# A change to a kernel

A Trainium2 kernel in Tile. Each change is traced through the code before it is run; then its result is given, and at the end why.

## The kernel

This version passes the check below.

~~~python
from contextlib import ExitStack
import concourse.bass as bass
import concourse.tile as tile
from concourse import mybir
from concourse.masks import make_identity
from concourse._compat import with_exitstack
F32 = mybir.dt.float32
BF16 = mybir.dt.bfloat16
F32R = mybir.dt.float32r
AF = mybir.ActivationFunctionType
ALU = mybir.AluOpType
AX = mybir.AxisListType
P = 128
N_HEADS = 32
GROUP = 64
LN_EPS = 1e-5
RMS_EPS = 2.0**-23
MASKED = -3.0e38
@with_exitstack
def macaron_block(
    ctx: ExitStack,
    tc: tile.TileContext,
    x: bass.AP,
    wq_t: bass.AP,
    wk_t: bass.AP,
    wv_t: bass.AP,
    wo_t: bass.AP,
    w_gate_up: bass.AP,
    w_proj: bass.AP,
    out: bass.AP,
):
    nc = tc.nc
    B, T, D = x.shape
    FF = w_proj.shape[1]
    TB, DC, FC = T // P, D // P, FF // P
    DK = D // N_HEADS
    NG = P // 32
    const = ctx.enter_context(tc.tile_pool(name="const", bufs=1))
    small = ctx.enter_context(tc.tile_pool(name="small", bufs=4))
    dram = ctx.enter_context(tc.tile_pool(name="dram", bufs=1, space=bass.MemoryType.DRAM))
    ps_acc = ctx.enter_context(tc.tile_pool(name="ps_acc", bufs=4, space=bass.MemoryType.PSUM))
    ps_mm = ctx.enter_context(tc.tile_pool(name="ps_mm", bufs=2, space=bass.MemoryType.PSUM))
    ps_tr = ctx.enter_context(tc.tile_pool(name="ps_tr", bufs=2, space=bass.MemoryType.PSUM))
    ident = const.tile([P, P], F32, name="ident")
    make_identity(nc, ident)
    ident16 = const.tile([P, P], BF16, name="ident16")
    nc.vector.tensor_copy(ident16, ident)
    ones = const.tile([P, 1], F32, name="ones")
    nc.vector.memset(ones, 1.0)
    mhalf = const.tile([P, TB], F32, name="mhalf")
    nc.vector.memset(mhalf, -0.5)
    scale = 1.0 / float(DK) ** 0.5
    keep0 = const.tile([P, 1], F32, name="keep0")
    keep1 = const.tile([P, 1], F32, name="keep1")
    nc.vector.memset(keep0, 0.0)
    nc.vector.memset(keep1, scale)
    for g in range(NG):
        nc.vector.memset(keep0[32 * g : 32 * g + DK], scale)
        nc.vector.memset(keep1[32 * g : 32 * g + DK], 0.0)
    window = const.tile([P, 2 * P], F32, name="window")
    nc.gpsimd.memset(window, 0.0)
    nc.gpsimd.affine_select(
        out=window, in_=window, compare_op=ALU.is_ge, fill=MASKED,
        base=P, pattern=[[-1, 2 * P]], channel_multiplier=1,
    )
    nc.gpsimd.affine_select(
        out=window, in_=window, compare_op=ALU.is_ge, fill=MASKED,
        base=0, pattern=[[1, 2 * P]], channel_multiplier=-1,
    )
    rows_a = [dram.tile([P, TB, D], F32, name=f"rows_a{b}") for b in range(B)]
    rows_b = [dram.tile([P, TB, D], F32, name=f"rows_b{b}") for b in range(B)]
    wgu_kept = [dram.tile([P, 2 * DC, P], F32, name=f"wgu_kept{c}") for c in range(FC)]
    wp_kept = [dram.tile([P, 2, D], F32, name=f"wp_kept{u}") for u in range(FC // 2)]
    def tokens(hbm, b):
        return hbm[b].rearrange("(t p) d -> p t d", p=P)
    def quantise(stage, src, dst, blocks, name):
        n0, n1 = src.shape[1], src.shape[2]
        ng = n0 * n1 // GROUP
        wf = stage.tile([P, n0, n1], F32, tag="wf", name=f"wf_{name}")
        nc.sync.dma_start(wf, src)
        wb = stage.tile([P, n0, n1], BF16, tag="wb", name=f"wb_{name}")
        nc.scalar.copy(wb, wf)
        def grouped(t):
            return t.rearrange("p a b -> p (a b)").rearrange("p (g e) -> p g e", e=GROUP)
        def spread(t):
            return t.unsqueeze(2).to_broadcast([P, ng, GROUP])
        ssum = small.tile([P, ng], F32, tag="q_sum", name=f"qsum_{name}")
        nc.vector.tensor_reduce(ssum, grouped(wb), AX.X, ALU.add, apply_absolute_value=True)
        sc = small.tile([P, ng], BF16, tag="q_sc", name=f"qsc_{name}")
        nc.vector.tensor_scalar(sc, ssum, 1.0 / GROUP, 1e-8, ALU.mult, ALU.max)
        hi = small.tile([P, ng], F32, tag="q_hi", name=f"qhi_{name}")
        lo = small.tile([P, ng], F32, tag="q_lo", name=f"qlo_{name}")
        nc.vector.tensor_scalar(hi, sc, 257.0 / 512.0, None, ALU.mult)
        nc.vector.tensor_scalar(lo, sc, -257.0 / 512.0, None, ALU.mult)
        above = stage.tile([P, n0, n1], BF16, tag="q_above", name=f"qa_{name}")
        below = stage.tile([P, n0, n1], BF16, tag="q_below", name=f"qb_{name}")
        nc.vector.tensor_tensor(grouped(above), grouped(wb), spread(hi), ALU.is_gt)
        nc.vector.tensor_tensor(grouped(below), grouped(wb), spread(lo), ALU.is_lt)
        nc.gpsimd.tensor_tensor(above, above, below, ALU.subtract)
        what = stage.tile([P, n0, n1], BF16, tag="q_what", name=f"qw_{name}")
        nc.gpsimd.tensor_tensor(grouped(what), grouped(above), spread(sc), ALU.mult)
        diff, wt = below, above
        nc.vector.tensor_tensor(diff, what, wb, ALU.subtract)
        nc.vector.tensor_tensor(wt, wb, diff, ALU.add)
        pt = ps_tr.tile([P, len(blocks), P], BF16, tag="tr", name=f"ptq_{name}")
        for n, (i, k) in enumerate(blocks):
            nc.tensor.transpose(pt[:, n, :], wt[:, i, k * P : (k + 1) * P], ident16)
        nc.scalar.copy(dst, pt)
    def quantise_gate_up(stage, wgu, c):
        src = w_gate_up.rearrange("(i c p) d -> c p i d", i=2, p=P)[c]
        blocks = [(i, k) for i in range(2) for k in range(DC)]
        quantise(stage, src, wgu[c], blocks, f"gu{c}")
        nc.sync.dma_start(wgu_kept[c], wgu[c].bitcast(F32))
    def quantise_proj(stage, wp, u):
        src = w_proj.rearrange("(i p) h -> p i h", p=P)[:, :, 2 * P * u : 2 * P * (u + 1)]
        blocks = [(i, k) for k in range(2) for i in range(DC)]
        dst = wp[u].rearrange("p k (i d) -> p (k i) d", d=P)
        quantise(stage, src, dst, blocks, f"p{u}")
        nc.sync.dma_start(wp_kept[u], wp[u].bitcast(F32))
    def inv_sqrt(dst, src):
        nc.gpsimd.tensor_tensor(dst, src, mhalf, ALU.pow)
    def norm(work, xspool, xt, split, name):
        mv = small.tile([P, TB, 2], F32, tag="mv", name=f"mv_{name}")
        for t in range(TB):
            st = small.tile([P, 6], F32, tag="st", name=f"st_{name}_{t}")
            nc.vector.bn_stats(st, xt[:, t, :])
            nc.vector.bn_aggr(mv[:, t, :], st)
        var = small.tile([P, TB], F32, tag="var", name=f"var_{name}")
        nc.vector.tensor_scalar(var, mv[:, :, 1], LN_EPS, None, ALU.add)
        rstd = small.tile([P, TB], F32, tag="rstd", name=f"rstd_{name}")
        inv_sqrt(rstd, var)
        if split:
            xs = xspool.tile([P, 2, DC, T], F32R, tag="xs", name=f"xs_{name}")
        else:
            xs = xspool.tile([P, DC, T], F32, tag="xs", name=f"xs_{name}")
        for t in range(TB):
            xn = work.tile([P, D], F32, tag="w", name=f"xn_{name}_{t}")
            nc.vector.tensor_scalar(
                xn, xt[:, t, :], mv[:, t, 0:1], rstd[:, t : t + 1], ALU.subtract, ALU.mult
            )
            pt = ps_tr.tile([P, DC, P], F32, tag="tr", name=f"ptn_{name}_{t}")
            for c in range(DC):
                nc.tensor.transpose(pt[:, c, :], xn[:, c * P : (c + 1) * P], ident)
            cols = slice(t * P, (t + 1) * P)
            if split:
                nc.scalar.copy(xs[:, 0, :, cols], pt)
                nc.vector.tensor_tensor(
                    xs[:, 1, :, cols], pt, xs[:, 0, :, cols].bitcast(F32), ALU.subtract
                )
            else:
                nc.scalar.copy(xs[:, :, cols], pt)
        return xs
    LAG = 2
    def ffn(work, hpool, wgu, wp, xt, xs, name, chunk):
        ops = [ps_acc.tile([P, D], F32, tag="acc", name=f"o_{name}_{t}") for t in range(TB)]
        sumsq = work.tile([P, T], F32, tag="ss", name=f"ss_{name}", bufs=2)
        hs = {}
        for c in range(FC + LAG):
            chunk(c)
            if c < FC:
                gu = []
                for i in range(2):
                    ps = ps_mm.tile([P, T], F32, tag="mm", name=f"gu_{name}_{c}_{i}")
                    for k in range(DC):
                        for s in range(2):
                            nc.tensor.matmul(
                                ps, wgu[c][:, i * DC + k, :], xs[:, s, k, :],
                                start=(k == 0 and s == 0), stop=(k == DC - 1 and s == 1),
                            )
                    gu.append(ps)
                sg = work.tile([P, T], F32, tag="w", name=f"sg_{name}_{c}")
                nc.scalar.activation(sg, gu[0], AF.Silu)
                h = work.tile([P, T], F32, tag="w", name=f"h_{name}_{c}")
                nc.vector.tensor_tensor(h, gu[1], sg, ALU.mult)
                hs[c] = hpool.tile([P, 2, T], F32R, tag="hs", name=f"hs_{name}_{c}")
                nc.scalar.copy(hs[c][:, 0, :], h)
                nc.vector.tensor_tensor(
                    hs[c][:, 1, :], h, hs[c][:, 0, :].bitcast(F32), ALU.subtract
                )
                if c == 0:
                    nc.gpsimd.tensor_tensor(sumsq, h, h, ALU.mult)
                else:
                    sq = work.tile([P, T], F32, tag="w", name=f"sq_{name}_{c}")
                    nc.gpsimd.tensor_tensor(sq, h, h, ALU.mult)
                    nc.gpsimd.tensor_tensor(sumsq, sumsq, sq, ALU.add)
            if c >= LAG:
                e = c - LAG
                ht = hs.pop(e)
                for t in range(TB):
                    for s in range(2):
                        nc.tensor.matmul(
                            ops[t], ht[:, s, t * P : (t + 1) * P], wp[e // 2][:, e % 2, :],
                            start=(e == 0 and s == 0), stop=(e == FC - 1 and s == 1),
                        )
        ms = ps_mm.tile([P, TB], F32, tag="mm", name=f"ms_{name}")
        for t in range(TB):
            nc.tensor.matmul(
                ms[:, t : t + 1], sumsq[:, t * P : (t + 1) * P], ones, start=True, stop=True
            )
        var = small.tile([P, TB], F32, tag="var", name=f"var_{name}")
        nc.vector.tensor_scalar(var, ms, 1.0 / FF, RMS_EPS, ALU.mult, ALU.add)
        rms = small.tile([P, TB], F32, tag="rstd", name=f"rms_{name}")
        inv_sqrt(rms, var)
        half = small.tile([P, TB], F32, tag="half", name=f"half_{name}")
        nc.vector.tensor_scalar(half, rms, 0.5, None, ALU.mult)
        for t in range(TB):
            nc.vector.scalar_tensor_tensor(
                xt[:, t, :], ops[t], half[:, t : t + 1], xt[:, t, :], ALU.mult, ALU.add
            )
    def ffn_stage(kind, source, target, first):
        with ExitStack() as s:
            wpool = s.enter_context(tc.tile_pool(name=f"weights_{kind}", bufs=1))
            xpool = s.enter_context(tc.tile_pool(name=f"x_{kind}", bufs=2))
            xspool = s.enter_context(tc.tile_pool(name=f"xs_{kind}", bufs=2))
            hpool = s.enter_context(tc.tile_pool(name=f"h_{kind}", bufs=3))
            work = s.enter_context(tc.tile_pool(name=f"work_{kind}", bufs=8))
            wgu = [wpool.tile([P, 2 * DC, P], F32R, name=f"wgu_{kind}{c}") for c in range(FC)]
            wp = [wpool.tile([P, 2, D], F32R, name=f"wp_{kind}{u}") for u in range(FC // 2)]
            xts, xss = {}, {}
            def prepare(b):
                xts[b] = xpool.tile([P, TB, D], F32, tag="x", name=f"x_{kind}{b}")
                nc.sync.dma_start(xts[b], source(b))
                xss[b] = norm(work, xspool, xts[b], True, f"{kind}{b}")
            prepare(0)
            for b in range(B):
                with ExitStack() as own:
                    stage = None
                    if b == 0 and first:
                        stage = own.enter_context(tc.tile_pool(name="stage", bufs=2))
                    def chunk(c):
                        if b == 0 and c < FC:
                            if first:
                                quantise_gate_up(stage, wgu, c)
                                if c % 2 == 0:
                                    quantise_proj(stage, wp, c // 2)
                            else:
                                nc.sync.dma_start(wgu[c].bitcast(F32), wgu_kept[c])
                                if c % 2 == 0:
                                    nc.sync.dma_start(wp[c // 2].bitcast(F32), wp_kept[c // 2])
                        if c == FC // 2 and b + 1 < B:
                            prepare(b + 1)
                    ffn(work, hpool, wgu, wp, xts[b], xss.pop(b), f"{kind}{b}", chunk)
                nc.sync.dma_start(target(b), xts.pop(b))
    def attention(work, qkv, attn_w, xt, xs, b):
        q0 = qkv.tile([P, DC, T], F32, tag="q0", name=f"q0_{b}")
        q1 = qkv.tile([P, DC, T], F32, tag="q1", name=f"q1_{b}")
        kT = qkv.tile([P, DC, T], F32, tag="kT", name=f"kT_{b}")
        v = qkv.tile([P, TB, D], F32, tag="v", name=f"v_{b}")
        for j in range(DC):
            for w in ("wq", "wk"):
                ps = ps_mm.tile([P, T], F32, tag="mm", name=f"{w}_{b}_{j}")
                for k in range(DC):
                    nc.tensor.matmul(
                        ps, attn_w[w][:, k, j * P : (j + 1) * P], xs[:, k, :],
                        start=(k == 0), stop=(k == DC - 1),
                    )
                if w == "wq":
                    nc.scalar.activation(q0[:, j, :], ps, AF.Copy, scale=keep0)
                    nc.scalar.activation(q1[:, j, :], ps, AF.Copy, scale=keep1)
                else:
                    nc.vector.tensor_copy(kT[:, j, :], ps)
        for t in range(TB):
            ps = ps_mm.tile([P, D], F32, tag="mm", name=f"wv_{b}_{t}")
            for k in range(DC):
                nc.tensor.matmul(
                    ps, xs[:, k, t * P : (t + 1) * P], attn_w["wv"][:, k, :],
                    start=(k == 0), stop=(k == DC - 1),
                )
            nc.vector.tensor_copy(v[:, t, :], ps)
        for t in range(TB):
            n = 2 if t else 1
            keys = slice((t + 1 - n) * P, (t + 1) * P)
            mask = window[:, (2 - n) * P :]
            rows = slice(t * P, (t + 1) * P)
            low = small.tile([P, N_HEADS], F32, tag="low", name=f"low_{b}_{t}", bufs=2)
            den = small.tile([P, N_HEADS], F32, tag="den", name=f"den_{b}_{t}", bufs=2)
            av = ps_mm.tile([P, D], F32, tag="mm", name=f"av_{b}_{t}")
            def probabilities(j, g):
                r = slice(32 * g, 32 * g + 32)
                sc = ps_acc.tile([P, 2, n, P], F32, tag="acc", name=f"sc_{b}_{t}_{j}_{g}")
                neg = work.tile([P, 2, n, P], F32, tag="w", name=f"neg_{b}_{t}_{j}_{g}")
                pr = work.tile([P, 2, n, P], F32, tag="w", name=f"pr_{b}_{t}_{j}_{g}")
                for i, q in enumerate((q0, q1)):
                    nc.tensor.matmul(
                        sc[:, i].rearrange("p n c -> p (n c)"), q[r, j, rows], kT[r, j, keys],
                        start=True, stop=True,
                    )
                for i in range(2):
                    hd = 2 * (NG * j + g) + i
                    flat = neg[:, i].rearrange("p n c -> p (n c)")
                    nc.vector.tensor_tensor_reduce(
                        out=flat, in0=sc[:, i].rearrange("p n c -> p (n c)"), in1=mask,
                        scale=-1.0, scalar=3.4e38, op0=ALU.add, op1=ALU.min,
                        accum_out=low[:, hd : hd + 1],
                    )
                    nc.scalar.activation(
                        pr[:, i].rearrange("p n c -> p (n c)"), flat, AF.Exp,
                        bias=low[:, hd : hd + 1], scale=-1.0, accum_out=den[:, hd : hd + 1],
                    )
                return pr
            def weighted(j, g, pr):
                pt = ps_tr.tile([P, 2, n, P], F32, tag="tr", name=f"pt_{b}_{t}_{j}_{g}")
                for i in range(2):
                    for m in range(n):
                        nc.tensor.transpose(pt[:, i, m, :], pr[:, i, m, :], ident)
                pT = work.tile([P, 2, n, P], F32, tag="w", name=f"pT_{b}_{t}_{j}_{g}")
                if g == NG - 1:
                    nc.scalar.copy(pT, pt)
                else:
                    nc.vector.tensor_copy(pT, pt)
                for i in range(2):
                    cols = slice((2 * (NG * j + g) + i) * DK, (2 * (NG * j + g) + i + 1) * DK)
                    for m in range(n):
                        nc.tensor.matmul(
                            av[:, cols], pT[:, i, m, :], v[:, t + 1 - n + m, cols],
                            start=(m == 0), stop=(m == n - 1),
                        )
            waiting = []
            for j in range(DC):
                done, waiting = waiting, [(j, g, probabilities(j, g)) for g in range(NG)]
                for args in done:
                    weighted(*args)
            for args in waiting:
                weighted(*args)
            rden = small.tile([P, N_HEADS], F32, tag="rden", name=f"rden_{b}_{t}", bufs=2)
            nc.vector.reciprocal(rden, den)
            o = work.tile([P, D], F32, tag="w", name=f"o_{b}_{t}")
            nc.vector.tensor_tensor(
                o.rearrange("p (h d) -> p h d", d=DK), av.rearrange("p (h d) -> p h d", d=DK),
                rden.unsqueeze(2).to_broadcast([P, N_HEADS, DK]), ALU.mult,
            )
            pt = ps_tr.tile([P, DC, P], F32, tag="tr", name=f"pto_{b}_{t}")
            for c in range(DC):
                nc.tensor.transpose(pt[:, c, :], o[:, c * P : (c + 1) * P], ident)
            oT = work.tile([P, DC, P], F32, tag="w", name=f"oT_{b}_{t}")
            nc.scalar.copy(oT, pt)
            ps = ps_mm.tile([P, D], F32, tag="mm", name=f"wo_{b}_{t}")
            for c in range(DC):
                nc.tensor.matmul(
                    ps, oT[:, c, :], attn_w["wo"][:, c, :], start=(c == 0), stop=(c == DC - 1)
                )
            nc.vector.tensor_tensor(xt[:, t, :], ps, xt[:, t, :], ALU.add)
    def attention_stage():
        with ExitStack() as s:
            wpool = s.enter_context(tc.tile_pool(name="weights_b", bufs=1))
            xpool = s.enter_context(tc.tile_pool(name="x_b", bufs=2))
            xspool = s.enter_context(tc.tile_pool(name="xs_b", bufs=2))
            qkv = s.enter_context(tc.tile_pool(name="qkv", bufs=2))
            work = s.enter_context(tc.tile_pool(name="work_b", bufs=16))
            attn_w = {}
            for name, src in (("wq", wq_t), ("wk", wk_t), ("wv", wv_t), ("wo", wo_t)):
                attn_w[name] = wpool.tile([P, DC, D], F32, name=f"{name}_sb")
                nc.sync.dma_start(attn_w[name], src.rearrange("(c p) e -> p c e", p=P))
            xts, xss = {}, {}
            def prepare(b):
                xts[b] = xpool.tile([P, TB, D], F32, tag="x", name=f"x_b{b}")
                nc.sync.dma_start(xts[b], rows_a[b])
                xss[b] = norm(work, xspool, xts[b], False, f"b{b}")
            prepare(0)
            for b in range(B):
                if b + 1 < B:
                    prepare(b + 1)
                attention(work, qkv, attn_w, xts[b], xss.pop(b), b)
                nc.sync.dma_start(rows_b[b], xts.pop(b))
    ffn_stage("a", lambda b: tokens(x, b), lambda b: rows_a[b], True)
    attention_stage()
    ffn_stage("c", lambda b: rows_b[b], lambda b: tokens(out, b), False)
def kernel(L0_attn_x, L0_attn_Wq, L0_attn_Wk, L0_attn_Wv, L0_attn_Wo, L0_ffn_w_gate_up, L0_ffn_w_proj):
    import numpy as np
    import concourse.bacc as bacc
    from concourse.bass_utils import run_bass_kernel_spmd
    nc = bacc.Bacc("TRN2", target_bir_lowering=False, num_devices=1)
    arrays = {
        "x_dram": L0_attn_x,
        "wq_t_dram": np.asarray(L0_attn_Wq).T,
        "wk_t_dram": np.asarray(L0_attn_Wk).T,
        "wv_t_dram": np.asarray(L0_attn_Wv).T,
        "wo_t_dram": np.asarray(L0_attn_Wo).T,
        "w_gate_up_dram": L0_ffn_w_gate_up,
        "w_proj_dram": L0_ffn_w_proj,
    }
    arrays = {name: np.ascontiguousarray(a) for name, a in arrays.items()}
    args = [
        nc.dram_tensor(name, a.shape, mybir.dt.from_np(a.dtype), kind="ExternalInput").ap()
        for name, a in arrays.items()
    ]
    args.append(nc.dram_tensor("out_dram", arrays["x_dram"].shape, F32, kind="ExternalOutput").ap())
    with tile.TileContext(nc) as tc:
        macaron_block(tc, *args)
    r = run_bass_kernel_spmd(nc, [arrays], core_ids=[0])
    return r.results[0]["out_dram"]
~~~

## The check

Each version is built for the chip and then run in the instruction-level simulator with its race detector on. The run must end, and the outputs must be finite and agree with the reference within bounds. A version can fail by a data race, a semaphore race, a deadlock, NaN or inf, wrong values, a read of memory that it has not written, or a refusal by the build. The simulator fills memory that was never written with NaN and refuses most reads of bytes that still belong to an earlier tile. Tile gives a tile its slot at its first write; tiles of one tag take their slots in the order in which the code first writes them, while other ready work may be reordered; a deadlock over slots is found when the kernel is built.

## Change 1, to the kernel above

~~~diff
--- before.py
+++ after.py
@@ -38,9 +38,6 @@
     const = ctx.enter_context(tc.tile_pool(name="const", bufs=1))
     small = ctx.enter_context(tc.tile_pool(name="small", bufs=4))
     dram = ctx.enter_context(tc.tile_pool(name="dram", bufs=1, space=bass.MemoryType.DRAM))
-    ps_acc = ctx.enter_context(tc.tile_pool(name="ps_acc", bufs=4, space=bass.MemoryType.PSUM))
-    ps_mm = ctx.enter_context(tc.tile_pool(name="ps_mm", bufs=2, space=bass.MemoryType.PSUM))
-    ps_tr = ctx.enter_context(tc.tile_pool(name="ps_tr", bufs=2, space=bass.MemoryType.PSUM))
     ident = const.tile([P, P], F32, name="ident")
     make_identity(nc, ident)
     ident16 = const.tile([P, P], BF16, name="ident16")
@@ -50,13 +47,19 @@
     mhalf = const.tile([P, TB], F32, name="mhalf")
     nc.vector.memset(mhalf, -0.5)
     scale = 1.0 / float(DK) ** 0.5
-    keep0 = const.tile([P, 1], F32, name="keep0")
-    keep1 = const.tile([P, 1], F32, name="keep1")
-    nc.vector.memset(keep0, 0.0)
-    nc.vector.memset(keep1, scale)
-    for g in range(NG):
-        nc.vector.memset(keep0[32 * g : 32 * g + DK], scale)
-        nc.vector.memset(keep1[32 * g : 32 * g + DK], 0.0)
+    by_group = ident.rearrange("p (g r) -> p g r", r=32)
+    half0 = const.tile([P, 1], F32, name="half0")
+    half1 = const.tile([P, 1], F32, name="half1")
+    at16 = const.tile([P, 1], F32, name="at16")
+    at0 = const.tile([P, 1], F32, name="at0")
+    nc.vector.tensor_reduce(half0, by_group[:, :, :DK], AX.XY, ALU.add)
+    nc.vector.tensor_reduce(half1, by_group[:, :, DK:], AX.XY, ALU.add)
+    nc.vector.tensor_reduce(at16, by_group[:, :, DK : DK + 1], AX.XY, ALU.add)
+    nc.vector.tensor_reduce(at0, by_group[:, :, 0:1], AX.XY, ALU.add)
+    scale0 = const.tile([P, 1], F32, name="scale0")
+    scale1 = const.tile([P, 1], F32, name="scale1")
+    nc.vector.tensor_scalar(scale0, half0, scale, None, ALU.mult)
+    nc.vector.tensor_scalar(scale1, half1, scale, None, ALU.mult)
     window = const.tile([P, 2 * P], F32, name="window")
     nc.gpsimd.memset(window, 0.0)
     nc.gpsimd.affine_select(
@@ -73,7 +76,7 @@
     wp_kept = [dram.tile([P, 2, D], F32, name=f"wp_kept{u}") for u in range(FC // 2)]
     def tokens(hbm, b):
         return hbm[b].rearrange("(t p) d -> p t d", p=P)
-    def quantise(stage, src, dst, blocks, name):
+    def quantise(stage, ps_tr, src, dst, blocks, name):
         n0, n1 = src.shape[1], src.shape[2]
         ng = n0 * n1 // GROUP
         wf = stage.tile([P, n0, n1], F32, tag="wf", name=f"wf_{name}")
@@ -106,39 +109,42 @@
         for n, (i, k) in enumerate(blocks):
             nc.tensor.transpose(pt[:, n, :], wt[:, i, k * P : (k + 1) * P], ident16)
         nc.scalar.copy(dst, pt)
-    def quantise_gate_up(stage, wgu, c):
+    def quantise_gate_up(stage, ps_tr, wgu, c):
         src = w_gate_up.rearrange("(i c p) d -> c p i d", i=2, p=P)[c]
         blocks = [(i, k) for i in range(2) for k in range(DC)]
-        quantise(stage, src, wgu[c], blocks, f"gu{c}")
+        quantise(stage, ps_tr, src, wgu[c], blocks, f"gu{c}")
         nc.sync.dma_start(wgu_kept[c], wgu[c].bitcast(F32))
-    def quantise_proj(stage, wp, u):
+    def quantise_proj(stage, ps_tr, wp, u):
         src = w_proj.rearrange("(i p) h -> p i h", p=P)[:, :, 2 * P * u : 2 * P * (u + 1)]
         blocks = [(i, k) for k in range(2) for i in range(DC)]
         dst = wp[u].rearrange("p k (i d) -> p (k i) d", d=P)
-        quantise(stage, src, dst, blocks, f"p{u}")
+        quantise(stage, ps_tr, src, dst, blocks, f"p{u}")
         nc.sync.dma_start(wp_kept[u], wp[u].bitcast(F32))
     def inv_sqrt(dst, src):
         nc.gpsimd.tensor_tensor(dst, src, mhalf, ALU.pow)
-    def norm(work, xspool, xt, split, name):
-        mv = small.tile([P, TB, 2], F32, tag="mv", name=f"mv_{name}")
-        for t in range(TB):
-            st = small.tile([P, 6], F32, tag="st", name=f"st_{name}_{t}")
-            nc.vector.bn_stats(st, xt[:, t, :])
-            nc.vector.bn_aggr(mv[:, t, :], st)
-        var = small.tile([P, TB], F32, tag="var", name=f"var_{name}")
-        nc.vector.tensor_scalar(var, mv[:, :, 1], LN_EPS, None, ALU.add)
-        rstd = small.tile([P, TB], F32, tag="rstd", name=f"rstd_{name}")
-        inv_sqrt(rstd, var)
+    def norm(work, xspool, psum, tag, xt, split, name):
         if split:
             xs = xspool.tile([P, 2, DC, T], F32R, tag="xs", name=f"xs_{name}")
         else:
             xs = xspool.tile([P, DC, T], F32, tag="xs", name=f"xs_{name}")
-        for t in range(TB):
+        mv = small.tile([P, TB, 2], F32, tag="mv", name=f"mv_{name}")
+        rstd = small.tile([P, TB], F32, tag="rstd", name=f"rstd_{name}")
+        def statistics():
+            for t in range(TB):
+                st = small.tile([P, 6], F32, tag="st", name=f"st_{name}_{t}")
+                nc.vector.bn_stats(st, xt[:, t, :])
+                nc.vector.bn_aggr(mv[:, t, :], st)
+            var = small.tile([P, TB], F32, tag="var", name=f"var_{name}")
+            nc.vector.tensor_scalar(var, mv[:, :, 1], LN_EPS, None, ALU.add)
+            inv_sqrt(rstd, var)
+        def block(t):
+            if t == 0:
+                statistics()
             xn = work.tile([P, D], F32, tag="w", name=f"xn_{name}_{t}")
             nc.vector.tensor_scalar(
                 xn, xt[:, t, :], mv[:, t, 0:1], rstd[:, t : t + 1], ALU.subtract, ALU.mult
             )
-            pt = ps_tr.tile([P, DC, P], F32, tag="tr", name=f"ptn_{name}_{t}")
+            pt = psum.tile([P, DC, P], F32, tag=tag, name=f"ptn_{name}_{t}")
             for c in range(DC):
                 nc.tensor.transpose(pt[:, c, :], xn[:, c * P : (c + 1) * P], ident)
             cols = slice(t * P, (t + 1) * P)
@@ -149,9 +155,9 @@
                 )
             else:
                 nc.scalar.copy(xs[:, :, cols], pt)
-        return xs
+        return xs, block
     LAG = 2
-    def ffn(work, hpool, wgu, wp, xt, xs, name, chunk):
+    def ffn(work, hpool, ps_acc, ps_mm, wgu, wp, xt, xs, name, chunk):
         ops = [ps_acc.tile([P, D], F32, tag="acc", name=f"o_{name}_{t}") for t in range(TB)]
         sumsq = work.tile([P, T], F32, tag="ss", name=f"ss_{name}", bufs=2)
         hs = {}
@@ -214,13 +220,19 @@
             xspool = s.enter_context(tc.tile_pool(name=f"xs_{kind}", bufs=2))
             hpool = s.enter_context(tc.tile_pool(name=f"h_{kind}", bufs=3))
             work = s.enter_context(tc.tile_pool(name=f"work_{kind}", bufs=8))
+            psum = bass.MemoryType.PSUM
+            ps_acc = s.enter_context(tc.tile_pool(name=f"ps_acc_{kind}", bufs=4, space=psum))
+            ps_mm = s.enter_context(tc.tile_pool(name=f"ps_mm_{kind}", bufs=2, space=psum))
+            ps_tr = s.enter_context(tc.tile_pool(name=f"ps_tr_{kind}", bufs=2, space=psum))
             wgu = [wpool.tile([P, 2 * DC, P], F32R, name=f"wgu_{kind}{c}") for c in range(FC)]
             wp = [wpool.tile([P, 2, D], F32R, name=f"wp_{kind}{u}") for u in range(FC // 2)]
             xts, xss = {}, {}
             def prepare(b):
                 xts[b] = xpool.tile([P, TB, D], F32, tag="x", name=f"x_{kind}{b}")
                 nc.sync.dma_start(xts[b], source(b))
-                xss[b] = norm(work, xspool, xts[b], True, f"{kind}{b}")
+                xss[b], block = norm(work, xspool, ps_tr, "tr", xts[b], True, f"{kind}{b}")
+                for t in range(TB):
+                    block(t)
             prepare(0)
             for b in range(B):
                 with ExitStack() as own:
@@ -230,138 +242,228 @@
                     def chunk(c):
                         if b == 0 and c < FC:
                             if first:
-                                quantise_gate_up(stage, wgu, c)
+                                quantise_gate_up(stage, ps_tr, wgu, c)
                                 if c % 2 == 0:
-                                    quantise_proj(stage, wp, c // 2)
+                                    quantise_proj(stage, ps_tr, wp, c // 2)
                             else:
                                 nc.sync.dma_start(wgu[c].bitcast(F32), wgu_kept[c])
                                 if c % 2 == 0:
                                     nc.sync.dma_start(wp[c // 2].bitcast(F32), wp_kept[c // 2])
                         if c == FC // 2 and b + 1 < B:
                             prepare(b + 1)
-                    ffn(work, hpool, wgu, wp, xts[b], xss.pop(b), f"{kind}{b}", chunk)
+                    ffn(work, hpool, ps_acc, ps_mm, wgu, wp, xts[b], xss.pop(b), f"{kind}{b}", chunk)
                 nc.sync.dma_start(target(b), xts.pop(b))
-    def attention(work, qkv, attn_w, xt, xs, b):
-        q0 = qkv.tile([P, DC, T], F32, tag="q0", name=f"q0_{b}")
-        q1 = qkv.tile([P, DC, T], F32, tag="q1", name=f"q1_{b}")
-        kT = qkv.tile([P, DC, T], F32, tag="kT", name=f"kT_{b}")
-        v = qkv.tile([P, TB, D], F32, tag="v", name=f"v_{b}")
-        for j in range(DC):
-            for w in ("wq", "wk"):
-                ps = ps_mm.tile([P, T], F32, tag="mm", name=f"{w}_{b}_{j}")
-                for k in range(DC):
-                    nc.tensor.matmul(
-                        ps, attn_w[w][:, k, j * P : (j + 1) * P], xs[:, k, :],
-                        start=(k == 0), stop=(k == DC - 1),
-                    )
-                if w == "wq":
-                    nc.scalar.activation(q0[:, j, :], ps, AF.Copy, scale=keep0)
-                    nc.scalar.activation(q1[:, j, :], ps, AF.Copy, scale=keep1)
-                else:
-                    nc.vector.tensor_copy(kT[:, j, :], ps)
-        for t in range(TB):
+    def attention_stage():
+        s = ExitStack()
+        psum = bass.MemoryType.PSUM
+        fixed = s.enter_context(tc.tile_pool(name="fixed_b", bufs=1))
+        xpool = s.enter_context(tc.tile_pool(name="x_b", bufs=2))
+        xspool = s.enter_context(tc.tile_pool(name="xs_b", bufs=2))
+        ring = s.enter_context(tc.tile_pool(name="ring_b", bufs=4))
+        probs = s.enter_context(tc.tile_pool(name="probs_b", bufs=3))
+        opool = s.enter_context(tc.tile_pool(name="o_b", bufs=8))
+        work = s.enter_context(tc.tile_pool(name="work_b", bufs=3))
+        ps_s = s.enter_context(tc.tile_pool(name="ps_s", bufs=5, space=psum))
+        ps_av = s.enter_context(tc.tile_pool(name="ps_av", bufs=1, space=psum))
+        ps_mm = s.enter_context(tc.tile_pool(name="ps_mm_b", bufs=2, space=psum))
+        attn_w = {}
+        for name, src in (("wv", wv_t), ("wq", wq_t), ("wk", wk_t), ("wo", wo_t)):
+            attn_w[name] = fixed.tile([P, DC, D], F32, name=f"{name}_sb")
+            nc.sync.dma_start(attn_w[name], src.rearrange("(c p) e -> p c e", p=P))
+        vones = [fixed.tile([P, TB, N_HEADS, 2 * DK], F32, name=f"vones{i}") for i in range(2)]
+        negs = [fixed.tile([P, TB, P], F32, name=f"negs{i}") for i in range(2)]
+        for tile_ in vones:
+            nc.gpsimd.memset(tile_, 1.0)
+        for tile_ in negs:
+            nc.gpsimd.memset(tile_, 0.0)
+        xss, norms = {}, {}
+        qs, ks, kz, pTs, avs, oTs = {}, {}, {}, {}, {}, {}
+        NJ = DC
+        units = B * NJ * TB
+        def of(u):
+            return u // TB // NJ, u // TB % NJ, u % TB
+        def normed(b, t):
+            if t == 0:
+                xt = xpool.tile([P, TB, D], F32, tag="x", name=f"x_b{b}")
+                nc.sync.dma_start(xt, rows_a[b])
+                xss[b], norms[b] = norm(work, xspool, ps_mm, "mm", xt, False, f"b{b}")
+            norms[b](t)
+        def project(w, b, j):
+            ps = ps_mm.tile([P, T], F32, tag="mm", name=f"{w}_{b}_{j}")
+            for k in range(DC):
+                nc.tensor.matmul(
+                    ps, attn_w[w][:, k, j * P : (j + 1) * P], xss[b][:, k, :],
+                    start=(k == 0), stop=(k == DC - 1),
+                )
+            return ps
+        def queries(i):
+            b, j = i // NJ, i % NJ
+            ps = project("wq", b, j)
+            qs[i] = [ring.tile([P, T], F32, tag=f"q{h}", name=f"q{h}_{i}") for h in range(2)]
+            nc.scalar.activation(qs[i][0], ps, AF.Copy, scale=scale0)
+            nc.scalar.activation(qs[i][1], ps, AF.Copy, scale=scale1)
+        def keys(i):
+            b, j = i // NJ, i % NJ
+            ps = project("wk", b, j)
+            ks[i] = ring.tile([P, T], F32, tag="k", name=f"k_{i}", bufs=3)
+            nc.vector.tensor_copy(ks[i], ps)
+            kz[i] = [ring.tile([P, T], F32, tag=f"kz{h}", name=f"kz{h}_{i}") for h in range(2)]
+            nc.scalar.activation(kz[i][0], ps, AF.Identity, scale=half0, bias=at16)
+            nc.scalar.activation(kz[i][1], ps, AF.Identity, scale=half1, bias=at0)
+        def values(b, t):
             ps = ps_mm.tile([P, D], F32, tag="mm", name=f"wv_{b}_{t}")
             for k in range(DC):
                 nc.tensor.matmul(
-                    ps, xs[:, k, t * P : (t + 1) * P], attn_w["wv"][:, k, :],
+                    ps, xss[b][:, k, t * P : (t + 1) * P], attn_w["wv"][:, k, :],
                     start=(k == 0), stop=(k == DC - 1),
                 )
-            nc.vector.tensor_copy(v[:, t, :], ps)
-        for t in range(TB):
+            nc.vector.tensor_copy(
+                vones[b % 2][:, t, :, :DK], ps.rearrange("p (h d) -> p h d", d=DK)
+            )
+        def scores_tile(name):
+            return [
+                ps_s.tile([P, 2, 2 * P], F32, tag="s", name=f"{name}_{g}") for g in range(NG)
+            ]
+        def maxima(u):
+            i, t = u // TB, u % TB
             n = 2 if t else 1
-            keys = slice((t + 1 - n) * P, (t + 1) * P)
-            mask = window[:, (2 - n) * P :]
-            rows = slice(t * P, (t + 1) * P)
-            low = small.tile([P, N_HEADS], F32, tag="low", name=f"low_{b}_{t}", bufs=2)
-            den = small.tile([P, N_HEADS], F32, tag="den", name=f"den_{b}_{t}", bufs=2)
-            av = ps_mm.tile([P, D], F32, tag="mm", name=f"av_{b}_{t}")
-            def probabilities(j, g):
-                r = slice(32 * g, 32 * g + 32)
-                sc = ps_acc.tile([P, 2, n, P], F32, tag="acc", name=f"sc_{b}_{t}_{j}_{g}")
-                neg = work.tile([P, 2, n, P], F32, tag="w", name=f"neg_{b}_{t}_{j}_{g}")
-                pr = work.tile([P, 2, n, P], F32, tag="w", name=f"pr_{b}_{t}_{j}_{g}")
-                for i, q in enumerate((q0, q1)):
+            at = slice((t + 1 - n) * P, (t + 1) * P)
+            tiles = scores_tile(f"sm_{u}")
+            for h in range(2):
+                for g in range(NG):
+                    r = slice(32 * g, 32 * g + 32)
                     nc.tensor.matmul(
-                        sc[:, i].rearrange("p n c -> p (n c)"), q[r, j, rows], kT[r, j, keys],
+                        tiles[g][:, h, : n * P], qs[i][h][r, t * P : (t + 1) * P], ks[i][r, at],
                         start=True, stop=True,
                     )
-                for i in range(2):
-                    hd = 2 * (NG * j + g) + i
-                    flat = neg[:, i].rearrange("p n c -> p (n c)")
+            neg = negs[i % 2]
+            for g in range(NG):
+                for h in range(2):
+                    col = 32 * g + (DK if h == 0 else 0)
+                    seen = work.tile([P, 2 * P], F32, tag="seen", name=f"seen_{u}_{g}_{h}", bufs=2)
                     nc.vector.tensor_tensor_reduce(
-                        out=flat, in0=sc[:, i].rearrange("p n c -> p (n c)"), in1=mask,
-                        scale=-1.0, scalar=3.4e38, op0=ALU.add, op1=ALU.min,
-                        accum_out=low[:, hd : hd + 1],
+                        out=seen[:, : n * P], in0=tiles[g][:, h, : n * P],
+                        in1=window[:, (2 - n) * P :], scale=-1.0, scalar=3.4e38,
+                        op0=ALU.add, op1=ALU.min, accum_out=neg[:, t, col : col + 1],
                     )
-                    nc.scalar.activation(
-                        pr[:, i].rearrange("p n c -> p (n c)"), flat, AF.Exp,
-                        bias=low[:, hd : hd + 1], scale=-1.0, accum_out=den[:, hd : hd + 1],
+        def subtract(i):
+            pt = ps_mm.tile([P, TB, P], F32, tag="mm", name=f"neg_{i}")
+            for t in range(TB):
+                nc.tensor.transpose(pt[:, t, :], negs[i % 2][:, t, :], ident)
+            flat = pt.rearrange("p t q -> p (t q)")
+            for h, at in enumerate((at16, at0)):
+                nc.vector.scalar_tensor_tensor(qs[i][h], flat, at, qs[i][h], ALU.mult, ALU.add)
+        def probabilities(u):
+            i, t = u // TB, u % TB
+            n = min(2, TB - t)
+            at = slice(t * P, (t + n) * P)
+            tiles = scores_tile(f"sp_{u}")
+            for h in range(2):
+                for g in range(NG):
+                    r = slice(32 * g, 32 * g + 32)
+                    nc.tensor.matmul(
+                        tiles[g][:, h, : n * P], kz[i][h][r, t * P : (t + 1) * P], qs[i][h][r, at],
+                        start=True, stop=True,
                     )
-                return pr
-            def weighted(j, g, pr):
-                pt = ps_tr.tile([P, 2, n, P], F32, tag="tr", name=f"pt_{b}_{t}_{j}_{g}")
-                for i in range(2):
-                    for m in range(n):
-                        nc.tensor.transpose(pt[:, i, m, :], pr[:, i, m, :], ident)
-                pT = work.tile([P, 2, n, P], F32, tag="w", name=f"pT_{b}_{t}_{j}_{g}")
+            pT = probs.tile([P, 2 * NG, 2 * P], F32, tag="pT", name=f"pT_{u}")
+            for g in range(NG):
+                under = pT[:, 2 * g : 2 * g + 2, : n * P]
                 if g == NG - 1:
-                    nc.scalar.copy(pT, pt)
+                    nc.vector.tensor_scalar(
+                        under, tiles[g][:, :, : n * P], -1.0, 0.0, ALU.mult, ALU.max
+                    )
                 else:
-                    nc.vector.tensor_copy(pT, pt)
-                for i in range(2):
-                    cols = slice((2 * (NG * j + g) + i) * DK, (2 * (NG * j + g) + i + 1) * DK)
-                    for m in range(n):
+                    nc.scalar.activation(under, tiles[g][:, :, : n * P], AF.Relu, scale=-1.0)
+            seen = pT[:, :, : n * P]
+            nc.scalar.activation(seen, seen, AF.Exp, scale=-1.0)
+            for m in range(n):
+                half = pT[:, :, m * P : (m + 1) * P]
+                sign = 1 if m == 0 else -1
+                nc.gpsimd.affine_select(
+                    out=half, in_=half, compare_op=ALU.is_ge, fill=0.0, base=0,
+                    pattern=[[0, 2 * NG], [sign, P]], channel_multiplier=-sign,
+                )
+            pTs[u] = pT
+        def weighted(u):
+            i, t = u // TB, u % TB
+            b, j = i // NJ, i % NJ
+            if t % 2 == 0:
+                avs[i] = ps_av.tile([P, 2, 2, P], F32, tag="av", name=f"av_{u}")
+            for h in range(2):
+                blocks = [(t - 1, 1), (t, 0)] if t else [(t, 0)]
+                for n, (block, m) in enumerate(blocks):
+                    for g in range(NG):
                         nc.tensor.matmul(
-                            av[:, cols], pT[:, i, m, :], v[:, t + 1 - n + m, cols],
-                            start=(m == 0), stop=(m == n - 1),
+                            avs[i][32 * g : 32 * g + 32, h, t % 2, :],
+                            vones[b % 2][:, block, 2 * (NG * j + g) + h, :],
+                            pTs[u - t + block][:, 2 * g + h, m * P : (m + 1) * P],
+                            start=(n == 0), stop=(n == len(blocks) - 1),
                         )
-            waiting = []
-            for j in range(DC):
-                done, waiting = waiting, [(j, g, probabilities(j, g)) for g in range(NG)]
-                for args in done:
-                    weighted(*args)
-            for args in waiting:
-                weighted(*args)
-            rden = small.tile([P, N_HEADS], F32, tag="rden", name=f"rden_{b}_{t}", bufs=2)
-            nc.vector.reciprocal(rden, den)
-            o = work.tile([P, D], F32, tag="w", name=f"o_{b}_{t}")
-            nc.vector.tensor_tensor(
-                o.rearrange("p (h d) -> p h d", d=DK), av.rearrange("p (h d) -> p h d", d=DK),
-                rden.unsqueeze(2).to_broadcast([P, N_HEADS, DK]), ALU.mult,
+        def normalised(u):
+            i, t = u // TB, u % TB
+            if t == 1:
+                oTs[i] = opool.tile([P, T], F32, tag="oT", name=f"oT_{i}")
+            ab = work.tile([P, 2, 2, P], F32, tag="ab", name=f"ab_{u}", bufs=2)
+            nc.scalar.copy(ab, avs.pop(i))
+            pt = ps_mm.tile([P, 2, 2, P], F32, tag="mm", name=f"abT_{u}")
+            for m in range(2):
+                for h in range(2):
+                    nc.tensor.transpose(pt[:, m, h, :], ab[:, h, m, :], ident)
+            rows = pt.rearrange("p m h (g r) -> p (m h) g r", r=32)
+            rden = small.tile([P, 4, NG, 1], F32, tag="rden", name=f"rden_{u}")
+            nc.vector.reciprocal(rden, rows[:, :, :, DK : DK + 1])
+            o = work.tile([P, 2, NG, 2, DK], F32, tag="o", name=f"o_{u}", bufs=2)
+            for m in range(2):
+                for h in range(2):
+                    nc.vector.tensor_tensor(
+                        o[:, m, :, h, :], rows[:, 2 * m + h, :, :DK],
+                        rden[:, 2 * m + h].to_broadcast([P, NG, DK]), ALU.mult,
+                    )
+            back = ps_mm.tile([P, 2, P], F32, tag="mm", name=f"oTp_{u}")
+            for m in range(2):
+                nc.tensor.transpose(
+                    back[:, m, :], o[:, m].rearrange("p g h d -> p (g h d)"), ident
+                )
+            nc.scalar.copy(
+                oTs[i][:, (t - 1) * P : (t + 1) * P], back.rearrange("p m q -> p (m q)")
             )
-            pt = ps_tr.tile([P, DC, P], F32, tag="tr", name=f"pto_{b}_{t}")
-            for c in range(DC):
-                nc.tensor.transpose(pt[:, c, :], o[:, c * P : (c + 1) * P], ident)
-            oT = work.tile([P, DC, P], F32, tag="w", name=f"oT_{b}_{t}")
-            nc.scalar.copy(oT, pt)
+        def output(b, t):
+            xr = work.tile([P, D], F32, tag="xr", name=f"xr_{b}_{t}")
+            nc.sync.dma_start(xr, rows_a[b][:, t, :])
             ps = ps_mm.tile([P, D], F32, tag="mm", name=f"wo_{b}_{t}")
-            for c in range(DC):
+            for j in range(NJ):
                 nc.tensor.matmul(
-                    ps, oT[:, c, :], attn_w["wo"][:, c, :], start=(c == 0), stop=(c == DC - 1)
-                )
-            nc.vector.tensor_tensor(xt[:, t, :], ps, xt[:, t, :], ALU.add)
-    def attention_stage():
-        with ExitStack() as s:
-            wpool = s.enter_context(tc.tile_pool(name="weights_b", bufs=1))
-            xpool = s.enter_context(tc.tile_pool(name="x_b", bufs=2))
-            xspool = s.enter_context(tc.tile_pool(name="xs_b", bufs=2))
-            qkv = s.enter_context(tc.tile_pool(name="qkv", bufs=2))
-            work = s.enter_context(tc.tile_pool(name="work_b", bufs=16))
-            attn_w = {}
-            for name, src in (("wq", wq_t), ("wk", wk_t), ("wv", wv_t), ("wo", wo_t)):
-                attn_w[name] = wpool.tile([P, DC, D], F32, name=f"{name}_sb")
-                nc.sync.dma_start(attn_w[name], src.rearrange("(c p) e -> p c e", p=P))
-            xts, xss = {}, {}
-            def prepare(b):
-                xts[b] = xpool.tile([P, TB, D], F32, tag="x", name=f"x_b{b}")
-                nc.sync.dma_start(xts[b], rows_a[b])
-                xss[b] = norm(work, xspool, xts[b], False, f"b{b}")
-            prepare(0)
-            for b in range(B):
-                if b + 1 < B:
-                    prepare(b + 1)
-                attention(work, qkv, attn_w, xts[b], xss.pop(b), b)
-                nc.sync.dma_start(rows_b[b], xts.pop(b))
+                    ps, oTs[NJ * b + j][:, t * P : (t + 1) * P], attn_w["wo"][:, j, :],
+                    start=(j == 0), stop=(j == NJ - 1),
+                )
+            nc.vector.tensor_tensor(xr, ps, xr, ALU.add)
+            nc.sync.dma_start(rows_b[b][:, t, :], xr)
+        AHEAD = 6
+        row = NJ * TB
+        for u in range(-row - row // 2, units + row):
+            i, t = u // TB, u % TB
+            b, j = i // NJ, i % NJ
+            if 0 <= u < units:
+                probabilities(u)
+            if 0 <= u + AHEAD < units:
+                maxima(u + AHEAD)
+                if (u + AHEAD) % TB == TB - 1:
+                    subtract((u + AHEAD) // TB)
+            if j == 2 and 0 <= b + 2 < B:
+                normed(b + 2, t)
+            if t == 0 and 0 <= b + 1 < B:
+                values(b + 1, j)
+            if t == 1 and 0 <= b - 1 < B:
+                output(b - 1, j)
+            if t == 2 and 0 <= i + 3 < B * NJ:
+                queries(i + 3)
+            if t == 3 and 0 <= i + 3 < B * NJ:
+                keys(i + 3)
+            if 0 <= u - 1 < units:
+                weighted(u - 1)
+                if (u - 1) % 2 == 1:
+                    normalised(u - 1)
+        s.close()
     ffn_stage("a", lambda b: tokens(x, b), lambda b: rows_a[b], True)
     attention_stage()
     ffn_stage("c", lambda b: rows_b[b], lambda b: tokens(out, b), False)
~~~

### Trace

1. The hunks, in order.
- The three global PSUM pools go; each stage opens its own.
- `keep0/keep1` give way to `half0, half1, at16, at0, scale0, scale1`, reduced from `ident`.
- `quantise*`, `norm` and `ffn` take PSUM pools as arguments; `norm` returns `xs, block`.
- `ffn_stage` opens PSUM pools of 4, 2 and 2 bufs.
- `attention_stage` is rewritten as a pipeline over `u`, with PSUM pools `ps_s` 5, `ps_av` 1, `ps_mm_b` 2, and tiles `vones`, `negs`, rings `q`, `k`, `kz`, `pT`, `oT`.

2. Shapes. `bn_stats` over D, the `[P, T]` fp32 PSUM tiles and `at16` point to D=512, DK=16, DC=NJ=4, NG=4. `values(b + 1, j)` uses j as t, and `acc` has 4 bufs, so TB=4, T=512, `row`=16. The input shapes are left out, so the value of B is not printed.

3. PSUM. The FFN stages use 4+2+2=8 banks. Attention uses 5+1+2=8. `s` `[P,2,256]`, `av` `[P,2,2,128]` and the largest `mm` tile are each 2048 B, one bank.

4. SBUF per partition in attention, in KiB:
- `fixed`: weights 32, `vones` 2×16=32, `negs` 4, total 68.
- `x_b` 16, `xs_b` 16.
- `ring`: q 2×4×2=16, k 3×2=6, kz 16, total 38.
- `probs` 3×8=24, `o_b` 8×2=16.
- `work`: w 6, seen 2, ab 4, o 2, xr 6, total 20.

The sum is 198. `const` adds ident 512 B, ident16 256 B, window 1024 B and eight small tiles, about 2 KiB. `small` tags at 4 bufs: `q_sum` has ng=1024/64=16, so 64 B; ten tags of at most 64 B give about 2.5 KiB. About 203 KiB stands against roughly 208 usable (the Trainium skill, "SBUF — State Buffer"). The FFN pools close before this stage opens, so it fits.

5. Constants. For partition p with r=p%32: `half0`=1 for r<16, `half1`=1 for r≥16, `at16`=1 at r=16, `at0`=1 at r=0. `kz[0]` = k·half0 + at16 puts a 1 in row 16, where `qs[0]` is zero until `subtract`. `kz[1]` does the same with row 0.

6. Schedule. u starts at −24: i=−6, b=−2, j=2, so `normed(0,t)` runs at u=−24..−21. `values(0,j)` runs at u=−16,−12,−8,−4 (b=−1, t=0). `queries(0)` is at u=−10, `keys(0)` at −9, `maxima(0)` at −6, `subtract(0)` at −3, `probabilities(0)` at 0. In general `queries(i)` is at 4i−10, `maxima` at 4i−6..4i−3, `probabilities` at 4i..4i+3. Every name is written before it is read.

7. Slot lifetimes; does any first write precede its evictee's last read in issue order?
- `q` (4): `queries(i+4)` at 4i+6, last read 4i+3. `kz(i+4)` at 4i+7. Clear.
- `k` (3): written at 4i+3, last read 4i−3.
- `xs` (2): `xs(b+2)` is written at 16b+8; `xs(b)` is last read by `keys(4b+3)` at 16b+3.
- `pT` (3): `pT(u)` evicts `pT(u−3)`, last read by `weighted(u−2)`, issued at u−1.
- `oT` (8): `oT(4b+8)` is first written at 16b+34; `output(b,3)` is at 16b+29.
- `av` (1): `normalised` copies it out before the next even `weighted`.
- `s` (5): each call takes four; the second takes a slot freed by evacuations issued in the previous call.
- `mm` (2): every tile is consumed in its own function; `back` needs only `pt`'s predecessor released.
No cycle arises.

8. Fixed tiles. `values(b+1,j)` writes `vones[(b+1)%2][:, j]` at 16b+4j. Batch b−1's last reader, `weighted(16b−1)`, is issued at u=16b, after `values(b+1,0)`. Does it see overwritten data? It has t=3 and reads blocks 2 and 3; only block 0 was overwritten, last read by `weighted(16b−3)` at 16b−2. Block 1 is overwritten at 16b+4. `negs[i%2]` is rewritten from 4i+2, after `subtract(i)` at 4i−3.

9. Values in `maxima`. The accumulator is min(−(s+mask)) = −max, stored in column 32g+16 (h=0) or 32g (h=1). Other columns keep the memset 0. After the transpose, row 32g+16 holds −max per query; `flat·at16 + qs[0]` adds it to row 16 only. The later matmul gives s−max with keys on partitions. In `maxima`, `ks` is unmasked but `qs[h]` has the other half zero, and `subtract` comes after all four `maxima`.

10. Exponent and mask. `Relu(scale=-1)` then `Exp(scale=-1)` gives exp(min(x,0)), finite and at most 1. The old `window` keeps p ≤ c ≤ p+128: in the previous block key ≥ query, in the own block key ≤ query. For m=0, q−k ≥ 0 is kept; for m=1, k−q ≥ 0 is kept. These match. At t=3, n=1 and only `pT[:, :, :128]` is written; its m=1 half would be read by t=4, which does not exist, since t=0 uses `[(t, 0)]`.

11. `weighted`. `lhsT` is `[128,32]`: 16 value columns and 16 ones; the output is 32 partitions × 128. Four groups g are open at once in one bank, each in its own quadrant; the Trainium skill, "PSUM — Partial Sum Buffer", states such groups are independent. Within a quadrant the h=0 group stops before h=1 starts, and a later start clears bits, not data. All of `av` is written by t%2=0,1 before `ab` is copied. After the transpose, column 32g+16 is the denominator, at least the max key's term near 1. `o` is ordered (g,h,d), matching rows j·128+32g+16h+d of `wo`.

12. Row tiles and banks. Score matmuls use partitions 32g, each g with its own PSUM tile, and both h share one row tile per bank. The `av` matmuls are column tiles with K=128. Evacuation of `tiles[g]` is by one engine per bank. The output at partition 96 (`avs[i][96:128]`) is new; the Trainium skill, "TensorE: Matmul & The Clock Gate", lists 0/32/64/96 as tile positions and reports a 4×4 packing, though it also notes a quadrant-3 bus fault.

13. Operands. `scalar_tensor_tensor` has one PSUM tensor input. `affine_select` and the memsets on GpSimd touch SBUF only. `Identity` carries the pointer bias. `ps` in `keys` is read by VectorE and ScalarE in one bank; Tile orders same-bank pairs of two engines. `reciprocal` has three free dims. `output` reloads `rows_a[b][:, t, :]` and stores every t of `rows_b[b]`: the last, `output(B−1,3)`, falls at units+13, inside `units + row`. The last `weighted` and `normalised` are at u=units.

14. `norm`. `statistics()` runs at t=0 before `xn`. `mv` and `rstd` live over four consecutive u, with 4 bufs.

15. Weighing. No fault certain on any schedule was found. The possible ones are a build refusal over the partition-96 output or the tight SBUF total, about 5 KiB free by step 4. The riskiest access is the `vones` overwrite at u=16b, closed by `blocks = [(t - 1, 1), (t, 0)]` at t=3 touching only blocks 2 and 3. The forecast is a pass.

Verdict before the run: it passes the check (chance of passing: 66 in 100).

### Result

The version passed the check. It also gave the right result on a Trainium2 chip.

## Why change 1 passed

A near version produced NaN or inf:

~~~text
NonfiniteError: dt.float32@sp_0_0_6579_set:[[512, 128], [1, 512]]_acted has 68 nonfinite elements, 0.103759765625%
~~~

From that version to this one:

~~~diff
--- before.py
+++ after.py
@@ -368,7 +368,13 @@
             pT = probs.tile([P, 2 * NG, 2 * P], F32, tag="pT", name=f"pT_{u}")
             for g in range(NG):
-                nc.scalar.activation(
-                    pT[:, 2 * g : 2 * g + 2, : n * P], tiles[g][:, :, : n * P], AF.Exp
-                )
+                under = pT[:, 2 * g : 2 * g + 2, : n * P]
+                if g == NG - 1:
+                    nc.vector.tensor_scalar(
+                        under, tiles[g][:, :, : n * P], -1.0, 0.0, ALU.mult, ALU.max
+                    )
+                else:
+                    nc.scalar.activation(under, tiles[g][:, :, : n * P], AF.Relu, scale=-1.0)
+            seen = pT[:, :, : n * P]
+            nc.scalar.activation(seen, seen, AF.Exp, scale=-1.0)
             for m in range(n):
                 half = pT[:, :, m * P : (m + 1) * P]
~~~

The weak point is the exponent in `probabilities`. `maxima` adds `window` before reducing, so the stored −max covers only keys inside a query's window. `probabilities` then computes s−max for every key and query pair of two blocks, and `affine_select(... fill=0.0 ...)` removes pairs outside the window only after `Exp`. For those pairs s−max can be positive, and fp32 exp overflows above about 88.7.

The clamp keeps it right. `AF.Relu, scale=-1.0`, or `-1.0, 0.0, ALU.mult, ALU.max` for the last g, gives max(−x, 0). `AF.Exp, scale=-1.0` then gives exp(min(x, 0)), at most 1. Kept pairs have x ≤ 0 up to rounding, so they are unaffected. The original kernel needed no clamp, because `in1=mask` entered before its `Exp`.

The near version applied `AF.Exp` directly to `tiles[g]`. The message names `sp_0_0`, the `scores_tile(f"sp_{u}")` tile for u=0, g=0, with 68 nonfinite of 128×512=65536 elements, 0.1038%. These are likely out-of-window pairs; the message does not list them.

The rule comes from the check and the message: a nonfinite result of an activation fails the run, even one a later fill would overwrite. The near version on a chip: not run. This version was right on the chip.

The trace in hindsight. Step 10 decided it, with "exp(min(x,0)), finite and at most 1", though it never said why x can be positive. Step 15 ranked the `vones` overwrite as riskiest instead; that ordering holds as traced, but the near run shows the clamp was the line at stake.

Step 2 inferred D=512, DK=16 and TB=4 without the input shapes, and steps 3 to 14 rest on that. Step 4's pool sum recounts to 198 KiB; its usable limit was approximate. The result settles both open doubts: the build accepted the SBUF total and the partition-96 output, and the chip run gave right values.

To carry over. When a change moves an attention mask from before `Exp` to after it while the maximum is still taken over the window only, check that the masked-out scores are clamped before `Exp`, since they can exceed that maximum and overflow.
